# A change to a kernel

A Trainium2 kernel in raw Bass. Each change is traced through the code before it is run; then its result is given, and at the end why.

## The inputs

The reference program's inputs, by name, type and shape:

~~~text
x: float32 [6250, 256]
src: int32 [100000]
dst: int32 [100000]
edge_weight: float32 [100000]
L0_gnn_W_weight: float32 [256, 256]
L0_gnn_W_bias: float32 [256]
L0_ffn_W_ih: float32 [1024, 256]
L0_ffn_W_hh: float32 [1024, 256]
L0_ffn_b_ih: float32 [1024]
L0_ffn_b_hh: float32 [1024]
L0_ffn_W_lin: float32 [2, 256]
L0_ffn_b_lin: float32 [2]
L0_ffn_fw_att: float32 [1, 256]
L0_ffn_bw_att: float32 [1, 256]
~~~

## The kernel

This version passes the check below. Parts that the changes do not touch are left out, as marked.

~~~python
from contextlib import ExitStack
import concourse.bass as bass
from concourse import mybir
N, D, E = 6250, 256, 100000
P = 128
G4 = 4 * D
H = D // 2
EP = 125
EC = E // EP
EMPTY = 64 * P
SEGS, SEGL = 125, 50
NB = SEGL
# ... lines 13 to 21 left out
TIL = tuple(-(-(EP * CC * n + NB * (P - 1)) // P) for n in PORTIONS)
# ... lines 23 to 27 left out
RING = 16
HALF = 8
AHEAD = 4
HOTS = 8
PSR = 4
# ... lines 33 to 38 stand in the diff
OU = 10
EPS = 1e-5
CLOSED = -1.0e4
def build(nc, A, out, slow_sweeps=SEGS - 1, tol=TOL):
    f32, i32, u8 = mybir.dt.float32, mybir.dt.int32, mybir.dt.uint8
# ... lines 44 to 48 left out
    ds = bass.ds
    RMAX = bass.bass_isa.ReduceOp.max
    sup_d = nc.dram_tensor("support_scratch", [N, D], f32).ap()
    rec_d = [nc.dram_tensor(f"record_scratch{p}", [RROWS[p], 2 * BLK], f32).ap() for p in range(2)]
    xp_d = nc.dram_tensor("gate_input_scratch", [SEGL, P, XC], f32).ap()
    with ExitStack() as ctx:
# ... lines 55 to 58 left out
        def sem(name):
            return ctx.enter_context(nc.semaphore(name))
        big_a = sb("big_a", [P, NB, D])
        big_b = sb("big_b", [P, NB, D])
        big_c = sb("big_c", [P, NB, D])
        consts = sb("consts_sb", [P, 5, P])
        ident, iota, before, shift, ones = (consts[:, i, :] for i in range(5))
# ... lines 66 to 74 left out
        w_gnn = sb("w_gnn", [P, 2, D])
        b_gnn = sb("b_gnn", [P, D])
# ... lines 77 to 83 left out
        fw = sb("fw", [P, D])
        bw = sb("bw", [P, D])
# ... lines 86 to 102 left out
        stats = sb("stats", [P, NB, 6])
# ... lines 104 to 127 left out
        src_sb = at(flat_pr, 0, EP, EC, dt=i32)
        dst_sb = at(flat_pr, EC, EP, EC, dt=i32)
        bk = at(flat_pr, 2 * EC, EP, EC, dt=bf16)
        w_sb = at(late, 0, EP, EC)
# ... lines 132 to 150 left out
        masks = [at(flat_a, 0, EP, 25, BB, CC, dt=bf16), at(flat_c, 7296, EP, 10, BB, CC, dt=bf16),
                 at(flat_c, 0, EP, 5, BB, CC, dt=bf16)]
        def mask(k, n):
            home, first = (0, 0) if k < 25 else (1, 25) if k < 35 else (2, 35)
            return masks[home][:, k - first:k - first + n, :, :]
        ring = at(flat_a, 0, P, RING, D)
        slot_h = at(flat_a, 4096, EP, 2, P, CC, dt=bf16)
        col_h = at(flat_a, 6656, EP, 2, NPOS, CC, dt=bf16)
        col_v = at(flat_a, 7296, EP, 2, 6, NPOS, CC, dt=bf16)
        rect = at(flat_a, 11136, P, -(-TMAX // P), 2 * P)
        spread = at(flat_a, 0, CHUNKS, CHUNKS, 2, BB)
        pos_i, slot_i, line_i, grp_i = (at(flat_a, 7296 + i * EC, EP, EC, dt=i32) for i in range(4))
        from_b, row_b = (at(flat_a, 11136 + i * SIDE * GRP * BB, P, SIDE, GRP, BB) for i in range(2))
        pack_i, low_i = (at(flat_a, 7296 + i * TMAX, P, TMAX, dt=i32) for i in range(2))
        act_if = at(flat_c, 4096, P, 2, 2, SEGS)
        prods = at(flat_c, 4600, P, 2, 2, SEGS)
        act_g = at(flat_c, 5100, P, 2, SEGS)
        c_s = at(flat_c, 5350, P, 2, 2, SEGS)
        act_o = at(flat_c, 5850, P, 2, SEGS)
        act_c = at(flat_c, 6100, P, 2, SEGS)
        h_s = at(flat_c, 6350, P, 2, 2, SEGS)
# ... lines 172 to 174 left out
        run, diff, base, t_s, t_o, w_even, w_odd = (late[0:SEGS, i * D:(i + 1) * D] for i in range(7))
        weighed = (w_even, w_odd)
        own = big_a[0:SEGS, :, :]
        x1 = big_b[0:SEGS, :, :]
        gate_in = [pr[:, q, 0:XC].rearrange("p (c k) -> p c k", c=8) for q in range(2)]
        bank = [pb(f"bank{i}", [P, 512]) for i in range(8)]
# ... lines 181 to 183 left out
        load_s = sem("load_sources")
        load_e = sem("load_edges")
        load_x = sem("load_x")
# ... lines 187 to 209 left out
        gi_r = sem("block_rows_staged")
        rec_l = sem("records_loaded")
        turned = sem("records_transposed")
        unpacked = sem("records_unpacked")
        go = sem("gpsimd_may_issue")
# ... lines 215 to 220 stand in the diff
        oh_r = sem("onehot_ready")
        prod = sem("tile_product_done")
        added = sem("tile_added")
        var_r = sem("variance_ready")
        sq = sem("sqrt_done")
# ... lines 226 to 244 left out
        a_o = [sem(f"act_o_done{x}") for x in range(2)]
        a_c = [sem(f"tanh_c_done{x}") for x in range(2)]
        p_r = [sem(f"state_products_ready{x}") for x in range(2)]
        c_r = [sem(f"c_ready{x}") for x in range(2)]
        h_r = [sem(f"h_ready{x}") for x in range(2)]
# ... lines 250 to 260 left out
        o_v = sem("outputs_done")
        segt = sem("segment_totals_ready")
        segp = sem("segment_prefix_done")
        res = sem("result_ready")
# ... lines 265 to 284 stand in the diff
            sp.dma_start(fw[:], A["fw"].partition_broadcast(P)).then_inc(load_w, 16)
            sp.dma_start(bw[:], A["bw"].partition_broadcast(P)).then_inc(load_w, 16)
            for i, name in enumerate(("b_ih", "b_hh", "w_lin")):
                sp.dma_start(rows_8[8 * i:min(8 * i + 8, 20), :], A[name].rearrange("(c p) -> c p", p=P)
                             ).then_inc(load_w, 16)
            def store_support(t, q):
                sp.wait_ge(pr_r, t + 1)
                sp.dma_start(sup_d.rearrange("(k l) f -> k l f", l=SEGL)[:, t, :], pr[0:SEGS, q, 0:D]
# ... lines 293 to 305 left out
            for name, tile in (("w_ih", w_ih), ("w_hh", w_hh)):
                sp.dma_start(tile[:, :, :], A[name].rearrange("(k p) f -> p k f", p=P)).then_inc(load_w, 16)
            load_records(1)
            def store_gate_input(j, l, q):
                sp.wait_ge(xe_r[1], j + 1)
                row = l if isinstance(l, int) else sp.snap(l)
                sp.dma_start(xp_d[ds(row, 1), :, :].rearrange("o p n -> p (o n)"), pr[:, q, 0:XC]).then_inc(st2[q], 16)
            with sp.Fori(0, LEAD // 2) as it:
                for q in range(2):
                    store_gate_input(it * 2 + q, it * 2 + (SEGL - LEAD + q), q)
            with sp.Fori(LEAD // 2, SEGL // 2) as it:
                for q in range(2):
                    store_gate_input(it * 2 + q, it * 2 + (q - LEAD), q)
            def load_gate_input(u, l, q):
# ... lines 320 to 322 left out
                sp.dma_start(pr[:, q, 0:XC], xp_d[ds(row, 1), :, :].rearrange("o p n -> p (o n)")).then_inc(xp_l[q], 16)
            for q in range(2):
                sp.wait_ge(st2[q], 16 * (SEGL // 2))
            with sp.Fori(SEGL // 2, WARM // 2) as it:
                for q in range(2):
                    load_gate_input(it * 2 + q, it * 2 + (q - LEAD), q)
# ... lines 329 to 334 stand in the diff
                with sp.Fori(0, slow_sweeps) as sweep:
# ... lines 336 to 346 stand in the diff
            G.memset(nothing[:, 0:max(RROWS) // P * 2 * BLK], 0.0).then_inc(zeroed, 1)
            pool.wait_ge(rec_zero, 32)
            def add_blocks(p, k, q, rows, earlier_chunks):
                pool.wait_ge(evac, k + 3)
                if not isinstance(earlier_chunks, int) or earlier_chunks > 0:
                    pool.wait_ge(scat[1 - q], earlier_chunks)
                pool.sem_inc(go, 1)
                for g in range(GRP):
                    pool.indirect_dma_start(
                        out=rec_d[p], out_offset=bass.IndirectOffsetOnAxis(ap=rows(g), axis=0),
                        in_=stg_r[:, q, g, :], in_offset=None, compute_op=ALU.add).then_inc(scat[q], 16)
# ... lines 358 to 360 left out
            def gather_half(first, at_tile, q, count):
                pool.wait_ge(gst, at_tile + 1)
                pool.sem_inc(go, 1)
                for j in range(count):
                    s = (first + q * HALF + j) % RING
# ... lines 366 to 377 left out
            with pool.Fori(1, TIL[0] // RING) as it:
# ... lines 379 to 386 left out
            with pool.Fori(0, TIL[1] // RING) as it:
# ... lines 388 to 392 left out
            def output(j, n, q):
                w = weighed[q]
                pool.wait_ge(terms_r, n + 1)
                if not isinstance(n, int) or n > 0:
                    pool.wait_ge(o_v, n)
                G.tensor_tensor(t_s, run, diff, ALU.mult)
                G.tensor_tensor(t_o, w, bw[0:SEGS, :], ALU.mult).then_inc(step_t, 1)
                pool.wait_ge(step_t, n + 1)
                G.tensor_tensor(run, run, w, ALU.add)
                G.tensor_tensor(t_s, t_s, t_o, ALU.subtract).then_inc(step_s, 1)
                pool.wait_ge(step_s, n + 1)
                mine = own[:, ds(j, 1), :].rearrange("k l f -> k (l f)")
                G.tensor_tensor(mine, mine, t_s, ALU.add).then_inc(o_v, 1)
# ... lines 406 to 408 left out
            with pool.Fori(1, SEGL // 2) as it:
# ... lines 410 to 421 left out
        def _(act):
            act.wait_ge(load_c, 32)
            nc.scalar.copy(slot_iota[:], iota.rearrange("p (s o) -> p s o", o=1).broadcast_to([P, P, CC]))
            nc.scalar.copy(chunk_eye[:], ident[0:CHUNKS, 0:CHUNKS]).then_inc(iota_r, 1)
            def sqrt_var(n, nth):
                act.wait_ge(var_r, nth)
                nc.scalar.activation(tmp[0:SEGS, 0:n], var[0:SEGS, 0:n], ACT.Sqrt).then_inc(sq, 1)
            def copy_transposed(t, q, ready, used, out_ready, first=False, at_bank=0):
                act.wait_ge(ready, t + 1)
                if not first:
# ... lines 432 to 434 left out
            sqrt_var(NB, 1)
            for t in range(NB):
                copy_transposed(t, t % 2, xt_p, pj, xt_r, t < 2, 4 + t % 2)
            def stage_gather(tile0, q, count=HALF):
                nc.scalar.copy(stg_g[:, q, 0:count], row_of[:, ds(tile0, count)]).then_inc(gst, 1)
            def stage_rows(k, q, done):
                act.wait_ge(scat[q], done)
                nc.scalar.copy(stg_i[:, q, :], where_b[:, ds(k, 1), :].rearrange("p o g -> p (o g)")).then_inc(gi_r, 1)
# ... lines 443 to 446 left out
            with act.Fori(1, TIL[0] // RING) as it:
# ... lines 448 to 460 left out
            with act.Fori(1, TIL[1] // RING) as it:
# ... lines 462 to 468 left out
            def copy_input(j, q, first=False):
                copy_transposed(j, q, xt_p2, pj2[1], xt_r2, first, 6)
            def seed(u, q, w):
                if not isinstance(u, int) or u >= 2:
                    for x in range(2):
                        act.wait_ge(a_o[x], u - 1)
# ... lines 475 to 477 left out
            def seed_made(u, q, w):
                act.wait_ge(xe_r[0], u + 1)
                act.wait_ge(xe_r[1], u + 1)
                seed(u, q, w)
            def seed_loaded(u, pair, q, w):
                act.wait_ge(xp_l[q], pair * 16 - (SEGL // 2 * 16 - 16))
                seed(u, q, w)
            sqrt_var(LEAD, 2)
# ... lines 486 to 515 stand in the diff
            with act.Fori((LEAD - 2) // 2, MADE // 2 - 1) as it:
                for q in range(2):
                    step(it * 2 + q, q, it * 2 + (q + 3))
                    seed_made(it * 2 + (q + 2), q, 1)
            step(MADE - 2, 0, SEGL - 1)
            seed_made(MADE, 0, 1)
            step(MADE - 1, 1)
            seed_made(MADE + 1, 1, 1)
            with act.Fori(MADE // 2, (WARM - 2) // 2) as it:
# ... lines 525 to 536 stand in the diff
                with act.Fori(0, slow_sweeps) as sweep:
                    u0, m0 = sweep * SEGL + STEPS, sweep * (SEGL // 2) + STEPS // 2
                    for q in range(2):
                        seed_loaded(u0 + q, m0, q, 2)
                    act.sem_inc(ago, 1)
# ... lines 542 to 551 stand in the diff
            def link(ins):
                count[0] += 1
                ins.then_inc(v, 1)
                dve.wait_ge(v, count[0])
# ... lines 556 to 562 stand in the diff
            dve.wait_ge(load_c, 32)
            V.tensor_scalar(band[:], iota[:, 0:2 * CHUNKS], float(CHUNKS - 1), None, ALU.is_equal)
            V.memset(run_c[:, 0:1], 0.0)
            dve.wait_ge(iota_r, 1)
            wide = [EP, SIDE, BB, CC]
            for k in range(0, CHUNKS, SIDE):
                V.tensor_tensor(
                    mask(k, SIDE),
                    bk[:, k * CC:(k + SIDE) * CC].rearrange("p (k o c) -> p k o c", o=1, c=CC).broadcast_to(wide),
                    slot_iota[0:EP, 0:BB, :].rearrange("p (o b) c -> p o b c", o=1).broadcast_to(wide),
                    ALU.is_equal).then_inc(masked, 1)
            V.scalar_tensor_tensor(rank_b[:], ident, float(RANKED), before, ALU.mult, ALU.add)
            link(V.tensor_reduce(sums[:, 0:1], before, AX.X, ALU.add))
            V.tensor_scalar(block_no[:, 1:2], sums[:, 0:1], -1.0, float(2 * P - 1), ALU.mult, ALU.add)
            link(V.tensor_scalar(block_no[:, 0:1], sums[:, 0:1], -1.0, float(P - 1), ALU.mult, ALU.add))
            split = float(PORTIONS[0])
# ... lines 579 to 585 stand in the diff
            link(V.tensor_scalar(val[:, 2, :], part_i, float(P), None, ALU.mult))
            link(V.tensor_scalar(part_i, dst_sb, 7, None, ALU.arith_shift_right))
            V.tensor_scalar(val[:, 4, :], part_i, float(P * P), None, ALU.mult)
            link(V.tensor_copy(val[:, 1, :], w_sb))
            link(V.tensor_tensor(part_f, w_sb, val[:, 1, :], ALU.subtract))
# ... lines 591 to 594 left out
            link(V.tensor_tensor_scan(cum[:, 0:hb], bank[4][0:CHUNKS, 0:hb], w_sb[0:CHUNKS, 0:hb], 0.0,
                                      ALU.add, ALU.bypass))
            link(V.tensor_tensor_scan(cum[:, hb:], bank[5][0:CHUNKS, 0:hb], w_sb[0:CHUNKS, 0:hb],
                                      cum[:, hb - 1:hb], ALU.add, ALU.bypass))
# ... lines 599 to 607 left out
            link(V.tensor_scalar(wi, bank[6][0:CHUNKS, P:P + BB], float(P - 1), None, ALU.add))
            link(V.tensor_scalar(wi, wi, 7, None, ALU.arith_shift_right))
            link(V.tensor_copy(tiles_f, wi))
            link(V.tensor_tensor_scan(ends, tiles_f, tiles_f, 0.0, ALU.add, ALU.bypass))
            V.tensor_copy(pause[:], ones[:, 0:1]).then_inc(ends_r, 1)
            link(V.tensor_tensor(runs_f, ends, tiles_f, ALU.subtract))
            link(V.scalar_tensor_tensor(wi, runs_f, float(P), bank[6][0:CHUNKS, 0:BB], ALU.mult, ALU.add))
# ... lines 615 to 618 left out
            link(V.scalar_tensor_tensor(wi, runs_f, float(BLK - 1), cnt, ALU.add, ALU.add))
            link(V.tensor_scalar(wi, wi, 4, None, ALU.arith_shift_right))
            link(V.tensor_copy(cnt, wi))
            link(V.tensor_tensor_scan(first_b, cnt, cnt, 0.0, ALU.add, ALU.bypass))
            link(V.tensor_tensor(first_b, first_b, cnt, ALU.subtract))
            link(V.tensor_tensor(row_d, row_d, first_b, ALU.subtract))
            link(V.scalar_tensor_tensor(runs_f, first_b, float(BLK), runs_f, ALU.mult, ALU.add))
            link(V.tensor_tensor(runs_f, runs_f, run_c[:, 0:BB], ALU.subtract))
            per = [CHUNKS, BB, CC]
            link(V.tensor_tensor(base_i.rearrange("k (b c) -> k b c", c=CC), cum.rearrange("k (b c) -> k b c", c=CC),
                                 runs_f.rearrange("k (b o) -> k b o", o=1).broadcast_to(per), ALU.add))
# ... lines 630 to 639 left out
            def take_ranks(k):
                x = 2 * (k % 2)
                dve.wait_ge(rank_p, k + 1)
                for y in range(2):
                    ins = V.tensor_reduce(
                        posf2[y][:, k * CC:(k + 1) * CC],
                        bank[x + y][0:EP, 0:hb].rearrange("p (b c) -> p c b", c=CC), AX.X, ALU.max)
# ... lines 647 to 663 left out
            for k in range(0, CHUNKS, SIDE):
                V.tensor_tensor(
                    spread[:, k:k + SIDE, :, :].rearrange("p k x b -> p k (x b)"),
                    several(block_c[:].rearrange("p x b -> p (x b)"), SIDE),
                    ident[0:CHUNKS, k:k + SIDE].rearrange("p (k o) -> p k o", o=1).broadcast_to(
                        [CHUNKS, SIDE, 2 * BB]), ALU.mult).then_inc(spread_r, 1)
            LINKS = 9
            def moments(at, slot):
                V.bn_stats(stats[0:SEGS, slot, :], x1[:, at, :])
            def variances(n, at, then):
                then(V.memset(pause[:], 0.0))
                def rows(a):
                    return a[0:SEGS, 0:n]
                even, odd = stats[0:SEGS, 0:n, 1], stats[0:SEGS, 0:n, 4]
                V.tensor_tensor(rows(var), stats[0:SEGS, 0:n, 2], stats[0:SEGS, 0:n, 5], ALU.add)
                V.tensor_tensor(rows(tmp), even, odd, ALU.add)
                then(V.tensor_tensor(rows(sums), even, odd, ALU.subtract))
                V.tensor_scalar(mean[0:SEGS, at:at + n], rows(tmp), 0.5, None, ALU.mult)
                then(V.tensor_tensor(rows(sums), rows(sums), rows(sums), ALU.mult))
                then(V.scalar_tensor_tensor(rows(var), rows(sums), D / 4.0, rows(var), ALU.mult, ALU.add))
                V.tensor_scalar(rows(var), rows(var), 1.0 / D, EPS, ALU.mult, ALU.add).then_inc(var_r, 1)
            def scales(n, at, nth, then):
                def rows(a):
                    return a[0:SEGS, 0:n]
                dve.wait_ge(sq, nth)
                dve.sem_inc(dgo, 1)
                then(V.reciprocal(rows(sums), rows(tmp)))
                then(V.tensor_tensor(rows(tmp), rows(sums), rows(sums), ALU.mult))
                then(V.tensor_tensor(rows(tmp), rows(tmp), rows(var), ALU.mult))
                then(V.tensor_scalar(rows(tmp), rows(tmp), -0.5, 1.5, ALU.mult, ALU.add))
                then(V.tensor_tensor(rstd[0:SEGS, at:at + n], rows(sums), rows(tmp), ALU.mult))
            def normalise(t, q, row, ready, free, first=False):
                if not first:
                    dve.wait_ge(free, t - 1)
                V.tensor_scalar(xn[0:SEGS, q:q + 1, :], x1[:, ds(row, 1), :], mean[0:SEGS, ds(row, 1)],
                                rstd[0:SEGS, ds(row, 1)], ALU.subtract, ALU.mult).then_inc(ready, 1)
            def evacuate_support(t, q, first=False):
                dve.wait_ge(pj, t + 1)
                if not first:
                    dve.wait_ge(st0[q], 16 * (t // 2))
                V.tensor_tensor(pr[0:SEGS, q, 0:D], bank[6 + q][0:SEGS, 0:D], b_gnn[0:SEGS, :], ALU.add
                                ).then_inc(pr_r, 1)
            def rows_of_blocks(i):
# ... lines 707 to 711 left out
                numbers = block_no[:].rearrange("p (o g w) -> p o g w", o=1, w=1).broadcast_to(shape)
                link(V.tensor_tensor(from_b, numbers, got[:, :, 0:1, :].broadcast_to(shape), ALU.is_ge))
                ins = V.tensor_tensor(row_b, from_b, got[:, :, 1:2, :].broadcast_to(shape), ALU.mult)
# ... lines 715 to 717 left out
                V.tensor_tensor(where_b[:, i * SIDE:(i + 1) * SIDE, :], from_b[:, :, :, 0],
                                several(block_no[:], SIDE), ALU.add).then_inc(where_r, 1)
            def build(k, q):
                dve.wait_ge(permed, k + 1)
                s = slot_b[:, ds(k * CC, CC)]
                c = col_b[:, ds(k * CC, CC)]
                V.tensor_tensor(col_h[:, q, :, :], several(c, NPOS), slot_iota[0:EP, 0:NPOS, :], ALU.is_equal
                                ).then_inc(col_r, 1)
                V.tensor_tensor(slot_h[:, q, :, :], several(s, P), slot_iota[0:EP, :, :], ALU.is_equal)
                dve.wait_ge(col_r, k + 1)
                shape = [EP, 6, NPOS, CC]
                V.tensor_tensor(
                    col_v[:, q, :, :, :],
                    col_h[:, q, :, :].rearrange("p (o n) c -> p o n c", o=1).broadcast_to(shape),
                    val[:, :, ds(k * CC, CC)].rearrange("p k (o c) -> p k o c", o=1).broadcast_to(shape),
                    ALU.mult).then_inc(built, 1)
            def copy_records(k, q, done):
# ... lines 735 to 738 left out
                for g in range(GRP):
                    ins = V.tensor_reduce(stg_r[:, q, g, :].rearrange("p (r v) -> p v r", v=2), got[:, g],
                                          AX.X, ALU.add)
                ins.then_inc(evac, 1)
            def unpack(p):
# ... lines 744 to 747 left out
                    ins = V.tensor_copy(pack_i[:, i:i + n], bank[i // 512][:, 0:n])
                    V.tensor_copy(w_of[:, a + i:a + i + n], bank[2 + i // 512][:, 0:n])
                link(ins)
                V.tensor_scalar(low_i[:, 0:T], pack_i[:, 0:T], P - 1, None, ALU.bitwise_and)
                link(V.tensor_scalar(pack_i[:, 0:T], pack_i[:, 0:T], 7, None, ALU.arith_shift_right))
# ... lines 753 to 759 stand in the diff
            dve.sem_inc(permed, 2)
            dve.sem_inc(evac, 2)
            dve.sem_inc(added, PSR)
            build(0, 0)
# ... lines 764 to 766 left out
            scales(NB, 0, 1, link)
# ... lines 768 to 788 left out
            def onehot(t, s):
                dve.wait_ge(prod, t + (RING - HOTS + 1))
                V.tensor_scalar(oneh[:, s % HOTS, 0:SEGS], iota[:, 0:SEGS], src_of[:, ds(t, 1)], w_of[:, ds(t, 1)],
                                ALU.is_equal, ALU.mult).then_inc(oh_r, 1)
            def add_tile(t, s, at):
                dve.wait_ge(prod, t + (RING + 1))
                dve.wait_ge(added, t + PSR)
                V.tensor_tensor(at, at, bank[4 + s % PSR][0:SEGS, 0:D], ALU.add).then_inc(added, 1)
            def blocks(t, n):
                dve.reg_load(regs[0:n], table[0:1, ds(t, n)])
                return [dve.snap(r, min_val=0, max_val=(NB - 1) * D) for r in regs[0:n]]
            def tiles(p, t, offset, n):
                vals = blocks(t, n)
                for j in range(n):
# ... lines 803 to 805 left out
                    add_tile(t + j, s, acc[0:SEGS, ds(vals[j], D)])
            K0 = PORTIONS[0]
            def portion(p):
# ... lines 809 to 812 left out
                with dve.Fori(0, whole) as it:
# ... lines 814 to 827 left out
            def row_of_input(j):
                return j + (SEGL - LEAD) if j < LEAD else j - LEAD
            def normalise_input(j, q, row, first=False):
                normalise(j, q, row, xn_r2, xt_p2, first)
            def take_input(j, q, first=False):
                for x in range(2):
                    dve.wait_ge(pj2[x], j + 1)
                    if not first:
                        dve.wait_ge(seeded[x], j - 1)
                        dve.wait_ge(st2[q], j * 8 - q * 8)
                    b = bias[:, 4 * x:4 * x + 4].rearrange("p (c o) -> p c o", o=1).broadcast_to([P, 4, SEGS])
                    V.tensor_tensor(gate_in[q][:, 4 * x:4 * x + 4, 2:XW],
                                    bank[4 + x][:, 0:4 * SEGS].rearrange("p (c k) -> p c k", c=4), b, ALU.add
                                    ).then_inc(xe_r[x], 1)
            for i in range(LEAD):
                moments(SEGL - LEAD + i, i)
            variances(LEAD, SEGL - LEAD, link)
            dve.wait_ge(load_w, 16 * 8)
            V.memset(h_s[:, 0, 0, :], 0.0).then_inc(h_r[0], 1)
            V.memset(h_s[:, 0, 1, :], 0.0).then_inc(h_r[1], 1)
            V.memset(c_s[:, 0, :, :], 0.0)
            dve.wait_ge(small_t, 1)
# ... lines 850 to 885 stand in the diff
                    dve.wait_ge(o_v, n - 1)
                h = bank[7][0:SEGS, 0:2 * (P + 1)].rearrange("k (x f) -> k x f", x=2)[:, :, 0:P]
                V.tensor_scalar(gate[:, q:q + 1], bank[7][0:SEGS, P:P + 1], b_gap[:, 0:1], None, ALU.is_gt
                                ).then_inc(gate_r, 1)
                V.scalar_tensor_tensor(own[:, ds(j, 1), :].rearrange("k l (x f) -> k (l x) f", x=2), h, 2.0,
                                       x1[:, ds(j, 1), :].rearrange("k l (x f) -> k (l x) f", x=2), ALU.mult, ALU.add)
# ... lines 892 to 902 stand in the diff
                    take_input(it * 2 + (q + 2), q)
                    normalise_input(it * 2 + (q + 4), q, it * 2 + (q + 4 - LEAD))
            for q in range(2):
                chain(SEGL - 4 + q, q)
                take_input(SEGL - 2 + q, q)
            V.tensor_tensor(diff, fw[0:SEGS, :], bw[0:SEGS, :], ALU.subtract)
            V.memset(run, 0.0).then_inc(begun, 1)
# ... lines 910 to 913 left out
            V.tensor_tensor(back[1][:, 0:1], cols_8[:, 19:20], cols_8[:, 17:18], ALU.subtract).then_inc(anew, 1)
            with dve.Fori(SEGL // 2 - 1, WARM // 2) as it:
                for q in range(2):
                    chain(it * 2 + q, q)
# ... lines 918 to 930 stand in the diff
            link(V.tensor_tensor(gap[:, 1, :, :], c_s[:, 0, :, 0:SEGS - 1], start[:, 1, :, 1:SEGS], ALU.subtract))
# ... lines 932 to 942 stand in the diff
                    dve.wait_ge(h_r[1], u0 + (sweep + 1))
                    V.tensor_copy(gap[:, 0, :, :], h_s[:, 0, :, 0:SEGS - 1])
                    V.tensor_copy(gap[:, 1, :, :], c_s[:, 0, :, 0:SEGS - 1]).then_inc(kept, 1)
                    dve.wait_ge(kept, sweep + 1)
                    V.memset(run, 0.0)
                    V.memset(h_s[:, 0, :, 0:1], 0.0)
                    V.memset(c_s[:, 0, :, 0:1], 0.0)
                    V.tensor_copy(c_s[:, 0, :, 1:SEGS], gap[:, 1, :, :])
# ... lines 951 to 979 stand in the diff
            hb = BB * CC // 2
            for k in range(CHUNKS):
                if k % SIDE == 0:
                    pe.wait_ge(masked, k // SIDE + 1)
                m = mask(k, 1).rearrange("p k b c -> p (k b c)")
                for y in range(2):
                    ins = mm(bank[4 + y][0:CHUNKS, 0:hb], band[0:EP, CHUNKS - 1 - k:2 * CHUNKS - 1 - k],
# ... lines 987 to 990 left out
            mm(bank[6][0:CHUNKS, 0:BB], earlier, cnt, start=True, stop=True)
            mm(bank[6][0:CHUNKS, P:P + BB], same, cnt, start=True, stop=True).then_inc(runs, 1)
            pe.wait_ge(ends_r, 1)
            mm(bank[7][0:NB, 0:2], ends[:, 0:NB], leader, start=True, stop=True).then_inc(ends_t, 1)
            pe.wait_ge(base_r, 1)
            def ranks(k):
# ... lines 997 to 1000 left out
                pick = chunk_eye[:, k:k + 1].broadcast_to([CHUNKS, EP])
                for y in range(2):
                    part = slice(y * hb, (y + 1) * hb)
                    mm(bank[x + y][0:EP, 0:hb], rank_b[0:EP, 0:EP], m[:, part], start=True, stop=False)
                    mm(bank[x + y][0:EP, 0:hb], pick, low_b[:, part], start=False, stop=False)
                    ins = mm(bank[x + y][0:EP, 0:hb], pick, high_b[:, part], start=False, stop=True)
                ins.then_inc(rank_p, 1)
            for k in range(CHUNKS):
                ranks(k)
                if k == 0:
                    pe.wait_ge(ge_done, 1)
                    one = band[0:NB, CHUNKS - 1:CHUNKS]
                    mm(bank[4][0:1, 0:512], one, tile_ge[:, 0:512], start=True, stop=True)
                    mm(bank[5][0:1, 0:TILES - 512], one, tile_ge[:, 512:TILES], start=True, stop=True
                       ).then_inc(table_s, 1)
            for i in range(CHUNKS // SIDE):
# ... lines 1017 to 1019 left out
                mm(bank[6 + i % 2][:, 0:SIDE * 2 * BB], ones[0:CHUNKS, :],
                   spread[:, i * SIDE:(i + 1) * SIDE, :, :].rearrange("p k x b -> p (k x b)"), start=True, stop=True
                   ).then_inc(wide_p, 1)
            def transpose_rows(t, q, ready, copied, done, first=False, at_bank=0):
                pe.wait_ge(ready, t + 1)
                if not first:
                    pe.wait_ge(copied, t - 1)
# ... lines 1027 to 1030 left out
            def project_support(t, q, first=False):
                pe.wait_ge(xt_r, t + 1)
                if not first:
                    pe.wait_ge(pr_r, t - 1)
                for k in range(2):
                    ins = mm(bank[6 + q][0:SEGS, 0:D], xt[:, q, k, 0:SEGS], w_gnn[:, k, :], start=k == 0, stop=k == 1)
                ins.then_inc(pj, 1)
            def permute(k, q):
                pe.wait_ge(built, k + 1)
                pe.wait_ge(evac, k + 1)
                for c in range(CC):
                    ins = mm(bank[q][:, 0:6 * NPOS], slot_h[:, q, :, c],
# ... lines 1043 to 1056 left out
            pe.sem_inc(prod, RING)
# ... lines 1058 to 1066 left out
            def tile(t, s, nth):
                pe.wait_ge(oh_r, t + 1)
                pe.wait_ge(gat[s % RING], nth * 16)
# ... lines 1070 to 1102 left out
            def project_input(j, q, first=False):
                pe.wait_ge(xt_r2, j + 1)
                for x in range(2):
                    if not first:
                        pe.wait_ge(xe_r[x], j)
                    for c in range(4):
                        g = (4 * x + c) * P
                        for k in range(2):
                            ins = mm(bank[4 + x][:, c * SEGS:(c + 1) * SEGS], w_ih[:, k, g:g + P],
                                     xt[:, q, k, 0:SEGS], start=k == 0, stop=k == 1)
                    ins.then_inc(pj2[x], 1)
            def recur(u, q, extra=0):
                def product(k, x, c):
                    g = (4 * x + c) * P
                    return mm(bank[2 * q + x][:, c * SEGS:(c + 1) * SEGS], w_hh[:, k, g:g + P], h_s[:, q, k, :],
# ... lines 1118 to 1120 left out
                pe.wait_ge(h_r[0], u + (extra + 1))
# ... lines 1122 to 1125 left out
                pe.wait_ge(h_r[1], u + (extra + 1))
# ... lines 1127 to 1134 left out
            def turn_back(n, q):
                if not isinstance(n, int) or n > 0:
                    pe.wait_ge(terms_r, n)
                mm(bank[7][0:SEGS, 0:P + 1], h_s[:, q, 0, :], back[0], start=True, stop=True)
                mm(bank[7][0:SEGS, P:2 * P + 1], h_s[:, q, 1, :], back[1], start=False, stop=True,
# ... lines 1140 to 1145 left out
            with pe.Fori(0, SEGL // 2 - 2) as it:
# ... lines 1147 to 1155 left out
            with pe.Fori(SEGL // 2 - 1, WARM // 2) as it:
# ... lines 1157 to 1159 left out
            recur(WARM, 0)
            recur(WARM + 1, 1)
            turn_back(0, 1)
            with pe.Fori(1, SEGL // 2) as it:
                recur(it * 2 + WARM, 0)
                turn_back(it * 2 - 1, 0)
                recur(it * 2 + (WARM + 1), 1)
                turn_back(it * 2, 1)
# ... lines 1168 to 1173 stand in the diff
                with pe.Fori(0, slow_sweeps) as sweep:
                    u0, n0 = sweep * SEGL + STEPS, sweep * SEGL + SEGL
                    recur(u0, 0, sweep + 1)
                    recur(u0 + 1, 1, sweep + 1)
                    turn_back(n0, 1)
                    pe.sem_inc(pgo, 1)
                    with pe.Fori(1, SEGL // 2) as it:
                        u, n = sweep * SEGL + it * 2 + STEPS, sweep * SEGL + it * 2 + SEGL
                        recur(u, 0, sweep + 1)
                        turn_back(n - 1, 0)
                        recur(u + 1, 1, sweep + 1)
                        turn_back(n, 1)
# ... lines 1186 to 1194 stand in the diff
    from concourse.bass_utils import run_bass_kernel_spmd as run
    def gates_first(a):
        parts = a.reshape(4, 2, H, *a.shape[1:])
        return parts[[2, 0, 1, 3]].swapaxes(0, 1).reshape(a.shape)
    def edges(name, empty):
        laid = np.full(EP * EC, empty, a[name].dtype)
# ... lines 1201 to 1206 left out
    consts[2] = np.triu(np.ones((P, P)), 1)
    consts[3] = np.eye(P, k=1)
    consts[4] = 1.0
    arrays = {
        "x": a["x"], "src": edges("src", EMPTY), "dst": edges("dst", 0), "edge_weight": edges("edge_weight", 0),
# ... lines 1212 to 1214 left out
        "w_lin": a["L0_ffn_W_lin"].reshape(2 * D), "b_lin": a["L0_ffn_b_lin"],
        "fw": a["L0_ffn_fw_att"].reshape(D), "bw": a["L0_ffn_bw_att"].reshape(D),
# ... lines 1217 to 1222 left out
    out = nc.dram_tensor("out", (N, D), mybir.dt.float32, kind="ExternalOutput").ap()
    build(nc, aps, out)
    r = run(nc, [arrays], core_ids=[0])
    return r.results[0]["out"]
~~~

## The check

Each version is built for the chip and then run in the instruction-level simulator with its race detector on. The run must end, and the outputs must be finite and agree with the reference within bounds. A version can fail by a data race, a semaphore race, a deadlock, NaN or inf, wrong values, a read of memory that it has not written, or a refusal by the build. The simulator fills memory that was never written with NaN and refuses most reads of bytes that still belong to an earlier tile.

## Change 1, to the kernel above

~~~diff
--- before.py
+++ after.py
@@ -33,6 +33,7 @@
 WARM = 64
 FIFTIETH, FRACTION = 5243, 18
 LEAD = WARM - SEGL
+STATS = 8
 XW = SEGS + 2
 XC = 8 * XW
 TOL = 2.0 ** -19
@@ -215,6 +216,7 @@
         dgo = sem("vector_may_loop")
         pgo = sem("tensor_may_loop")
         ago = sem("scalar_may_loop")
+        sgo = sem("sync_may_end")
         gst = sem("gather_rows_staged")
         gat = [sem(f"gathered{i}") for i in range(RING)]
         ends_r = sem("bucket_ends_ready")
@@ -265,20 +267,31 @@
         out_s = sem("result_stored")
         block = ctx.enter_context(nc.Block())
         STEPS = WARM + SEGL
+        STORES = SEGL // OU * 32
+        def homes(x, far):
+            if far:
+                return (bank[4][:, x * 2 * SEGS:(x + 1) * 2 * SEGS].rearrange("p (c k) -> p c k", c=2),
+                        bank[5 + x][:, 0:SEGS])
+            return act_if[:, x, :, :], act_o[:, x, :]
         def scattered(n, q):
             return 2 * 16 * ((n + 1 - q) // 2)
+        PARTS = ((0, 112), (112, SEGS))
         @block.sync
         def _(sp):
-            sp.dma_start(src_sb, A["src"].rearrange("(p c) -> p c", p=EP)).then_inc(load_s, 16)
+            def load_edges_of(tile, name, loaded):
+                for a, b in PARTS:
+                    sp.dma_start(tile[a:b, :], A[name].rearrange("(p c) -> p c", p=EP)[a:b, :]).then_inc(loaded, 16)
+            load_edges_of(src_sb, "src", load_s)
             sp.dma_start(consts[:], A["consts"].rearrange("k p f -> p k f")).then_inc(load_c, 16)
-            sp.dma_start(w_sb, A["edge_weight"].rearrange("(p c) -> p c", p=EP)).then_inc(load_e, 16)
-            sp.dma_start(dst_sb, A["dst"].rearrange("(p c) -> p c", p=EP)).then_inc(load_e, 16)
+            load_edges_of(w_sb, "edge_weight", load_e)
+            load_edges_of(dst_sb, "dst", load_e)
             sp.dma_start(tile_iota, A["tile_iota"][0:TMAX].partition_broadcast(NB)).then_inc(load_c, 16)
             sp.wait_ge(zeroed, 1)
             for p in range(2):
                 sp.dma_start(rec_d[p].rearrange("(p a) k -> p (a k)", p=P),
                              nothing[:, 0:RROWS[p] // P * 2 * BLK]).then_inc(rec_zero, 16)
-            sp.dma_start(x1, A["x"].rearrange("(k l) f -> k l f", l=SEGL)).then_inc(load_x, 16)
+            for a, b in PARTS:
+                sp.dma_start(x1[a:b, :, :], A["x"].rearrange("(k l) f -> k l f", l=SEGL)[a:b, :, :]).then_inc(load_x, 16)
             sp.dma_start(w_gnn[:, :, :], A["w_gnn"].rearrange("(k p) f -> p k f", p=P)).then_inc(load_g, 16)
             sp.dma_start(b_gnn[:], A["b_gnn"].partition_broadcast(P)).then_inc(load_g, 16)
             sp.dma_start(b_lin[:], A["b_lin"].partition_broadcast(SEGS)).then_inc(load_w, 16)
@@ -329,6 +342,13 @@
             with sp.Fori(WARM // 2, STEPS // 2) as it:
                 for q in range(2):
                     load_gate_input(it * 2 + q, it * 2 + (q - WARM), q)
+            def store_result(nth):
+                for i in range(SEGL // OU):
+                    sp.wait_ge(res, nth * (SEGL // OU) + i + 1)
+                    for a, b in PARTS:
+                        sp.dma_start(out.rearrange("(k l) f -> k l f", l=SEGL)[a:b, i * OU:(i + 1) * OU, :],
+                                     own[a:b, i * OU:(i + 1) * OU, :]).then_inc(out_s, 16)
+            store_result(0)
             sp.wait_ge(flg, 1)
             ok = sp.value_load(flag[0:1, 0:1], min_val=0, max_val=1)
             with sp.If(ok == 0):
@@ -336,11 +356,10 @@
                     with sp.Fori(0, SEGL // 2) as it:
                         for q in range(2):
                             load_gate_input(sweep * SEGL + it * 2 + (STEPS + q), it * 2 + q, q)
-            for i in range(SEGL // OU):
-                sp.wait_ge(res, i + 1)
-                sp.dma_start(out.rearrange("(k l) f -> k l f", l=SEGL)[:, i * OU:(i + 1) * OU, :],
-                             own[:, i * OU:(i + 1) * OU, :]).then_inc(out_s, 16)
-            sp.wait_ge(out_s, 16 * (SEGL // OU))
+                store_result(1)
+                sp.wait_ge(out_s, STORES * 2)
+                sp.sem_inc(sgo, 1)
+            sp.wait_ge(out_s, STORES)
         @block.gpsimd
         def _(pool):
             G = nc.gpsimd
@@ -486,30 +505,40 @@
             copy_input(0, 0, True)
             copy_input(1, 1, True)
             copy_input(2, 0)
-            sqrt_var(SEGL - LEAD, 3)
             act.preload_act_table_set("sigmoid_and_others")
             act.wait_ge(bits, 1)
             seed_made(0, 0, 0)
             seed_made(1, 1, 0)
-            def gates(u, q, x):
+            def gates(u, q, x, far):
                 g = bank[2 * q + x]
+                i_f, o_g = homes(x, far)
                 act.wait_ge(g_r[x], u + 1)
-                nc.scalar.activation(act_if[:, x, :, :], g[:, SEGS:3 * SEGS].rearrange("p (c k) -> p c k", c=2),
+                nc.scalar.activation(i_f, g[:, SEGS:3 * SEGS].rearrange("p (c k) -> p c k", c=2),
                                      ACT.Sigmoid).then_inc(a_if[x], 1)
                 nc.scalar.activation(act_g[:, x, :], g[:, 0:SEGS], ACT.Tanh).then_inc(a_g[x], 1)
-                nc.scalar.activation(act_o[:, x, :], g[:, 3 * SEGS:4 * SEGS], ACT.Sigmoid).then_inc(a_o[x], 1)
+                nc.scalar.activation(o_g, g[:, 3 * SEGS:4 * SEGS], ACT.Sigmoid).then_inc(a_o[x], 1)
             def tanh_c(u, q, x):
                 act.wait_ge(c_r[x], u + 1)
                 nc.scalar.activation(act_c[:, x, :], c_s[:, 1 - q, x, :], ACT.Tanh).then_inc(a_c[x], 1)
-            def step(u, q, copied=None):
-                gates(u, q, 0)
+            def step(u, q, copied=None, far=False):
+                gates(u, q, 0, far)
                 tanh_c(u, q, 0)
-                gates(u, q, 1)
+                gates(u, q, 1, far)
                 if copied is not None:
                     copy_input(copied, 1 - q)
                 tanh_c(u, q, 1)
             MADE = SEGL - 2
-            with act.Fori(0, (LEAD - 2) // 2) as it:
+            with act.Fori(0, STATS // 2) as it:
+                for q in range(2):
+                    step(it * 2 + q, q, it * 2 + (q + 3))
+                    seed_made(it * 2 + (q + 2), q, 0)
+            step(STATS, 0, STATS + 3)
+            sqrt_var(SEGL - LEAD, 3)
+            act.preload_act_table_set("sigmoid_and_others")
+            seed_made(STATS + 2, 0, 0)
+            step(STATS + 1, 1, STATS + 4)
+            seed_made(STATS + 3, 1, 0)
+            with act.Fori(STATS // 2 + 1, (LEAD - 2) // 2) as it:
                 for q in range(2):
                     step(it * 2 + q, q, it * 2 + (q + 3))
                     seed_made(it * 2 + (q + 2), q, 0)
@@ -525,12 +554,15 @@
                 for q in range(2):
                     step(it * 2 + q, q)
                     seed_loaded(it * 2 + (q + 2), it + 1, q, 1)
-            with act.Fori((WARM - 2) // 2, STEPS // 2 - 1) as it:
-                for q in range(2):
-                    step(it * 2 + q, q)
+            for q in range(2):
+                step(WARM - 2 + q, q)
+                seed_loaded(WARM + q, WARM // 2, q, 2)
+            with act.Fori(WARM // 2, STEPS // 2 - 1) as it:
+                for q in range(2):
+                    step(it * 2 + q, q, far=True)
                     seed_loaded(it * 2 + (q + 2), it + 1, q, 2)
             for q in range(2):
-                step(STEPS - 2 + q, q)
+                step(STEPS - 2 + q, q, far=True)
             act.wait_ge(flg, 1)
             ok = act.value_load(flag[0:1, 0:1], min_val=0, max_val=1)
             with act.If(ok == 0):
@@ -542,10 +574,10 @@
                     with act.Fori(0, SEGL // 2 - 1) as it:
                         u, m = sweep * SEGL + it * 2 + STEPS, sweep * (SEGL // 2) + it + STEPS // 2
                         for q in range(2):
-                            step(u + q, q)
+                            step(u + q, q, far=True)
                             seed_loaded(u + (q + 2), m + 1, q, 2)
                     for q in range(2):
-                        step(u0 + (SEGL - 2 + q), q)
+                        step(u0 + (SEGL - 2 + q), q, far=True)
         @block.vector
         def _(dve):
             count = [0]
@@ -556,7 +588,7 @@
             V = nc.vector
             def several(a, n):
                 return a.rearrange("p (o c) -> p o c", o=1).broadcast_to([a.shape[0], n, a.shape[1]])
-            dve.wait_ge(load_s, 16)
+            dve.wait_ge(load_s, 32)
             link(V.tensor_scalar(bk_i, src_sb, float(FIFTIETH), None, ALU.mult))
             link(V.tensor_scalar(slot_of, bk_i, FRACTION, None, ALU.arith_shift_right))
             link(V.scalar_tensor_tensor(bk, slot_of, -float(SEGL), src_sb, ALU.mult, ALU.add))
@@ -579,7 +611,7 @@
             link(V.tensor_scalar(first_p, block_no[0:CHUNKS, 0:1], split, None, ALU.is_lt))
             link(V.tensor_scalar(same, iota[0:CHUNKS, 0:CHUNKS], split, first_p, ALU.is_lt, ALU.is_equal))
             link(V.tensor_tensor(earlier, same, before[0:CHUNKS, 0:CHUNKS], ALU.mult))
-            dve.wait_ge(load_e, 32)
+            dve.wait_ge(load_e, 64)
             dve.wait_ge(rec_zero, 32)
             link(V.tensor_copy(val[:, 0, :], slot_of))
             link(V.tensor_scalar(part_i, dst_sb, P - 1, None, ALU.bitwise_and))
@@ -753,7 +785,7 @@
                 V.tensor_copy(row_of[:, a:a + T], pack_i[:, 0:T]).then_inc(unpacked, 1)
                 link(V.tensor_copy(src_of[:, a:a + T], low_i[:, 0:T]))
                 dve.wait_ge(unpacked, p + 1)
-            dve.wait_ge(load_x, 16)
+            dve.wait_ge(load_x, 32)
             for b in range(NB):
                 moments(b, b)
             variances(NB, 0, link)
@@ -850,36 +882,24 @@
             link(V.tensor_copy(cols_8[:], bank[7][:, 0:20]))
             V.tensor_tensor(bias[:], cols_8[:, 0:8], cols_8[:, 8:16], ALU.add)
             scales(LEAD, SEGL - LEAD, 2, link)
-            first_rest = 0
-            def more_moments(n):
-                for i in range(first_rest, first_rest + n):
-                    moments(i, i)
-                return first_rest + n
             normalise_input(0, 0, row_of_input(0), True)
             normalise_input(1, 1, row_of_input(1), True)
-            first_rest = more_moments(4)
             normalise_input(2, 0, row_of_input(2))
-            first_rest = more_moments(8)
             take_input(0, 0, True)
             normalise_input(3, 1, row_of_input(3))
-            first_rest = more_moments(10)
             take_input(1, 1, True)
-            first_rest = more_moments(SEGL - LEAD - first_rest)
-            variances(SEGL - LEAD, 0, link)
-            scales(SEGL - LEAD, 0, 3, link)
-            def chain(u, q):
+            def chain(u, q, far=False):
                 for x in range(2):
+                    i_f, o_g = homes(x, far)
+                    kept_c = i_f[:, 1, :] if far else prods[:, x, 1, :]
                     dve.wait_ge(a_if[x], u + 1)
-                    V.tensor_tensor(prods[:, x, 1, :], c_s[:, q, x, :], act_if[:, x, 1, :], ALU.mult)
+                    V.tensor_tensor(kept_c, i_f[:, 1, :], c_s[:, q, x, :], ALU.mult)
                     dve.wait_ge(a_g[x], u + 1)
-                    V.tensor_tensor(prods[:, x, 0, :], act_g[:, x, :], act_if[:, x, 0, :], ALU.mult
-                                    ).then_inc(p_r[x], 1)
+                    V.tensor_tensor(prods[:, x, 0, :], i_f[:, 0, :], act_g[:, x, :], ALU.mult).then_inc(p_r[x], 1)
                     dve.wait_ge(p_r[x], u + 1)
-                    V.tensor_tensor(c_s[:, 1 - q, x, :], prods[:, x, 0, :], prods[:, x, 1, :], ALU.add
-                                    ).then_inc(c_r[x], 1)
+                    V.tensor_tensor(c_s[:, 1 - q, x, :], kept_c, prods[:, x, 0, :], ALU.add).then_inc(c_r[x], 1)
                     dve.wait_ge(a_c[x], u + 1)
-                    V.tensor_tensor(h_s[:, 1 - q, x, :], act_o[:, x, :], act_c[:, x, :], ALU.mult
-                                    ).then_inc(h_r[x], 1)
+                    V.tensor_tensor(h_s[:, 1 - q, x, :], o_g, act_c[:, x, :], ALU.mult).then_inc(h_r[x], 1)
             def terms(n, j, q):
                 dve.wait_ge(back_r, n + 1)
                 if not isinstance(n, int) or n >= 2:
@@ -892,11 +912,27 @@
                 dve.wait_ge(gate_r, n + 1)
                 V.tensor_scalar(weighed[q].rearrange("k (x f) -> k x f", x=2), h, gate[:, q:q + 1], None, ALU.mult
                                 ).then_inc(terms_r, 1)
-            with dve.Fori(0, (LEAD - 4) // 2) as it:
+            rest = SEGL - LEAD
+            def moments_of(first, n):
+                for i in range(n):
+                    V.bn_stats(stats[0:SEGS, ds(first + i, 1), :].rearrange("p o k -> p (o k)"),
+                               x1[:, ds(first + i, 1), :].rearrange("p o f -> p (o f)"))
+            with dve.Fori(0, STATS // 2) as it:
                 for q in range(2):
                     chain(it * 2 + q, q)
                     take_input(it * 2 + (q + 2), q)
                     normalise_input(it * 2 + (q + 4), q, it * 2 + (q + 4 + SEGL - LEAD))
+                    moments_of(it * (2 * rest // STATS) + q * (rest // STATS), rest // STATS)
+            for i in range(rest // STATS * STATS, rest):
+                moments(i, i)
+            variances(rest, 0, link)
+            chain(STATS, 0)
+            take_input(STATS + 2, 0)
+            normalise_input(STATS + 4, 0, row_of_input(STATS + 4))
+            chain(STATS + 1, 1)
+            take_input(STATS + 3, 1)
+            normalise_input(STATS + 5, 1, row_of_input(STATS + 5))
+            scales(rest, 0, 3, link)
             with dve.Fori((LEAD - 4) // 2, SEGL // 2 - 2) as it:
                 for q in range(2):
                     chain(it * 2 + q, q)
@@ -918,13 +954,13 @@
             dve.wait_ge(h_r[1], WARM + 1)
             V.tensor_copy(start[:, 0, :, :], h_s[:, 0, :, :])
             V.tensor_copy(start[:, 1, :, :], c_s[:, 0, :, :])
-            chain(WARM, 0)
-            chain(WARM + 1, 1)
+            chain(WARM, 0, True)
+            chain(WARM + 1, 1, True)
             terms(0, 0, 0)
             with dve.Fori(1, SEGL // 2) as it:
-                chain(it * 2 + WARM, 0)
+                chain(it * 2 + WARM, 0, True)
                 terms(it * 2 - 1, it * 2 - 1, 1)
-                chain(it * 2 + (WARM + 1), 1)
+                chain(it * 2 + (WARM + 1), 1, True)
                 terms(it * 2, it * 2, 0)
             dve.wait_ge(h_r[1], STEPS + 1)
             V.tensor_tensor(gap[:, 0, :, :], h_s[:, 0, :, 0:SEGS - 1], start[:, 0, :, 1:SEGS], ALU.subtract)
@@ -932,11 +968,25 @@
             V.tensor_reduce(gmax[:], gap.rearrange("p s x k -> p (s x k)"), AX.X, ALU.max,
                             apply_absolute_value=True).then_inc(gapd, 1)
             terms(SEGL - 1, SEGL - 1, 1)
+            def finish(nth):
+                dve.wait_ge(segp, nth + 1)
+                link(V.tensor_tensor(base, bank[5][0:SEGS, D:2 * D], bw[0:SEGS, :], ALU.mult))
+                link(V.tensor_tensor(t_s, bank[5][0:SEGS, 0:D], diff, ALU.mult))
+                link(V.tensor_tensor(base, base, t_s, ALU.add))
+                for i in range(SEGL // OU):
+                    part_o = own[:, i * OU:(i + 1) * OU, :]
+                    V.tensor_tensor(part_o, part_o, base.rearrange("k (o f) -> k o f", o=1).broadcast_to(
+                        [SEGS, OU, D]), ALU.add).then_inc(res, 1)
+            dve.wait_ge(o_v, SEGL)
+            dve.sem_inc(segt, 1)
+            finish(0)
             dve.wait_ge(gapa, 1)
             V.tensor_scalar(flag[:], gall[0:1, :], tol, None, ALU.is_le).then_inc(flg, 1)
             dve.wait_ge(flg, 1)
             ok = dve.value_load(flag[0:1, 0:1], min_val=0, max_val=1)
             with dve.If(ok == 0):
+                dve.wait_ge(out_s, STORES)
+                dve.sem_inc(dgo, 1)
                 with dve.Fori(0, slow_sweeps) as sweep:
                     u0, n0 = sweep * SEGL + STEPS, sweep * SEGL + SEGL
                     dve.wait_ge(o_v, n0)
@@ -951,29 +1001,20 @@
                     for x in range(2):
                         V.tensor_copy(h_s[:, 0, x, 1:SEGS], gap[:, 0, x, :]).then_inc(h_r[x], 1)
                     dve.wait_ge(h_r[1], u0 + (sweep + 2))
-                    chain(u0, 0)
-                    chain(u0 + 1, 1)
+                    chain(u0, 0, True)
+                    chain(u0 + 1, 1, True)
                     terms(n0, 0, 0)
                     dve.sem_inc(dgo, 1)
                     with dve.Fori(1, SEGL // 2) as it:
                         u, n = sweep * SEGL + it * 2 + STEPS, sweep * SEGL + it * 2 + SEGL
-                        chain(u, 0)
+                        chain(u, 0, True)
                         terms(n - 1, it * 2 - 1, 1)
-                        chain(u + 1, 1)
+                        chain(u + 1, 1, True)
                         terms(n, it * 2, 0)
                     terms(n0 + (SEGL - 1), SEGL - 1, 1)
                 dve.wait_ge(o_v, SEGL * (slow_sweeps + 1))
-                dve.sem_inc(dgo, 1)
-            dve.wait_ge(o_v, SEGL)
-            dve.sem_inc(segt, 1)
-            dve.wait_ge(segp, 1)
-            V.tensor_tensor(base, bank[5][0:SEGS, D:2 * D], bw[0:SEGS, :], ALU.mult)
-            link(V.tensor_tensor(t_s, bank[5][0:SEGS, 0:D], diff, ALU.mult))
-            link(V.tensor_tensor(base, base, t_s, ALU.add))
-            for i in range(SEGL // OU):
-                part_o = own[:, i * OU:(i + 1) * OU, :]
-                V.tensor_tensor(part_o, part_o, base.rearrange("k (o f) -> k o f", o=1).broadcast_to([SEGS, OU, D]),
-                                ALU.add).then_inc(res, 1)
+                dve.sem_inc(segt, 1)
+                finish(1)
         @block.tensor
         def _(pe):
             mm = nc.tensor.matmul
@@ -1168,6 +1209,11 @@
             for x in range(2):
                 pe.wait_ge(h_r[x], STEPS + 1)
             turn_back(SEGL - 1, 0)
+            def prefix(nth):
+                pe.wait_ge(segt, nth + 1)
+                mm(bank[5][0:SEGS, 0:D], before[0:SEGS, 0:SEGS], run, start=True, stop=True)
+                mm(bank[5][0:SEGS, D:2 * D], ones[0:SEGS, 0:SEGS], run, start=True, stop=True).then_inc(segp, 1)
+            prefix(0)
             pe.wait_ge(flg, 1)
             ok = pe.value_load(flag[0:1, 0:1], min_val=0, max_val=1)
             with pe.If(ok == 0):
@@ -1186,9 +1232,7 @@
                     for x in range(2):
                         pe.wait_ge(h_r[x], u0 + (sweep + SEGL + 2))
                     turn_back(n0 + (SEGL - 1), 0)
-            pe.wait_ge(segt, 1)
-            mm(bank[5][0:SEGS, 0:D], before[0:SEGS, 0:SEGS], run, start=True, stop=True)
-            mm(bank[5][0:SEGS, D:2 * D], ones[0:SEGS, 0:SEGS], run, start=True, stop=True).then_inc(segp, 1)
+                prefix(1)
 def kernel(**inputs):
     import numpy as np
     import concourse.bacc as bacc
~~~

### Trace

1. Diff in order.
- `STATS = 8`; semaphore `sgo`.
- `STORES = SEGL // OU * 32` = 160. `homes` maps far steps to banks 4, 5 and 6.
- Loads of src, weight, dst and x are split into partitions 0..111 and 112..124. The matching waits become 32, 64 and 32.
- `store_result(0)` moves ahead of the flag. `store_result(1)` sits inside the If with `sgo`.
- ScalarE: `gates` and `step` take `far`. `sqrt_var(..., 3)` moves to after step 8. The loops are cut at 8, 10 and 64.
- VectorE: the remaining moments move into the first `Fori`. `variances` and `scales` move after it. `chain` takes `far`. `finish(nth)` is new.
- TensorE: `prefix(nth)` replaces the tail products.

2. Split loads. `load_s` receives 2 × 16 = 32 and the wait is 32. `load_e` receives 4 × 16 = 64, waited at 64. `load_x` receives 32, waited at 32. Each wait asks for every issued increment, so a partial sum cannot satisfy it. On the shared-semaphore hazard, the Trainium skill's DMA page says only the full count means all data landed; the full counts are used here. Ranges 0:112 and 112:125 cover 125 partitions. Other waits on these semaphores, if any, are in left-out lines.

3. Do far steps collide in PSUM? For x = 0, ScalarE writes bank 4 columns 0..249 and bank 5. For x = 1 it writes bank 4 columns 250..499 and bank 6. The danger is ScalarE writing bank 4 for x = 1 while VectorE still reads bank 4 for x = 0. VectorE's last bank 4 access for x = 0 is the add that reads `kept_c` and increments `c_r[0]`. ScalarE runs `tanh_c(u, q, 0)`, which waits `c_r[x], u + 1`, before `gates(u, q, 1, far)`. That orders them. VectorE's read of `o_g` for x = 0 is in bank 5, while ScalarE then writes banks 4 and 6. For the next step, `tanh_c(u, q, 1)` has waited on `c_r[1]`, and `g_r` depends on TensorE's `h_r` waits, so banks 5 and 6 have been read.

4. Who held banks 4 to 6 before step 64? `take_input` ends at j = 49, beside chain 47. `copy_input` from bank 6 ends likewise. ScalarE's first far write is at u = 64, whose `g_r` follows `h_r` of chain 63. This is ordered. Far begins at 64 on both engines: ScalarE's `Fori(WARM // 2, ...)` and VectorE's `chain(WARM, 0, True)`.

5. Operand legality. The PSUM page allows VectorE one tensor input from PSUM. `kept_c` takes `i_f[:, 1, :]` (PSUM) and `c_s` (SBUF). The add takes `kept_c` (PSUM) and `prods` (SBUF). h takes `o_g` (PSUM) and `act_c` (SBUF). Each has one, all fp32, and the in-place multiply matches element for element. The add's read of `kept_c` follows a wait on `p_r`, raised by the later instruction of the same in-order engine.

6. Tail. `finish(0)` waits `segp` 1, which needs `segt` 1, which needs `o_v` 50. TensorE issues `turn_back(SEGL - 1, 0)` before `prefix(0)`, so the chain closes with no cycle. Bank 5 is free then, because the last chain's h has read it. On the slow path ScalarE writes bank 5 only after `flg`, which VectorE raises after `finish(0)`. `own` is rewritten only after `dve.wait_ge(out_s, STORES)`: 5 × 2 × 16 = 160, all of the first stores. The second stores wait `res` 6..10, which only `finish(1)` raises. The final counts reach 320 inside the If.

7. ScalarE's early schedule. The loop `it` = 0..3 runs steps 0..7, copies 3..10 and seeds 2..9. Then come step 8 with copy 11, sqrt on `var_r` 3, seed 10, step 9 with copy 12, and seed 11. `Fori(5, 6)` does steps 10 and 11, copies 13 and 14, and seeds 12 and 13. VectorE's loop does chains 0..7, takes 2..9 and normalises 4..11. It then does variances, chain 8, take 10, normalise 12, chain 9, take 11, normalise 13 and scales. Copy 12 needs normalise 12, which precedes scales. Copy 14 needs normalise 14, which follows scales, and scales needs only the sqrt after step 8. No cycle. `tmp` and `var` are untouched by chain, take and normalise between the two.

8. Do the dynamic moments cover rows 0..35? `rest = SEGL - LEAD` = 50 - 14 = 36. The call is `moments_of(it * (2 * rest // STATS) + q * (rest // STATS), rest // STATS)`. `rest // STATS` = 4. `2 * rest // STATS` evaluates left to right: 72 // 8 = 9, not 8. By trip:
- it = 0: rows 0..3 and 4..7.
- it = 1: first = 9, rows 9..12 and 13..16.
- it = 2: first = 18, rows 18..21 and 22..25.
- it = 3: first = 27, rows 27..30 and 31..34.

The remainder loop `range(rest // STATS * STATS, rest)` is 32..35. Rows 8, 17 and 26 are never computed.

9. What do slots 8, 17 and 26 hold when `variances(rest, 0, link)` reads `stats[0:SEGS, 0:n, ...]`? Slot 8 was last written by `moments(SEGL - LEAD + i, i)` with i = 8, the moments of row 44. Slots 17 and 26 were last written by the first pass, `for b in range(NB): moments(b, b)`, before the aggregation. The second pass exists because x1 has changed since; the accumulation lines are partly left out. All are finite and written, so neither NaN nor an unwritten read arises.

10. Does anything refresh these rows later? `scales(rest, 0, 3, link)` derives `rstd` for rows 0..35 from the same `var`. `normalise_input` for j = 22, 31 and 40 uses `mean` and `rstd` of rows 8, 17 and 26. The printed lines have no other writer. Three of fifty steps of every segment receive wrongly normalised input, which feeds the recurrence, h, the gates and the running sums. Row 8 uses another row's mean and deviation outright. The replaced code ran `more_moments` over every row 0..35.

11. Weighing. The bank sharing in far steps closes through `c_r`, and the early stores close through `out_s`. The stride of 9 against blocks of 4 + 4 is certain on every schedule. It gives finite, misnormalised rows 8, 17 and 26. The forecast is wrong values; the only doubt is whether the bounds are loose enough to hide the shift.

Verdict before the run: it gives wrong values (chance of passing: 5 in 100).

### Result

The version failed with a data race.

~~~text
RaceCondition: Single-core race (core 0)
WRITE(stats) without proper synchronization with prior op WRITE(stats) which is DVE instruction #2500, but this WRITE is only synchronized with DVE instructions through #2494.
Prior Instruction I-3913 : DVE BNStats out=[dt.float32@stats_set:R[DVE_tmp_3926][[300, 125], [1, 6]]] in=[dt.float32@big_b_set:R[DVE_tmp_3920][[12800, 125], [1, 256]]] 
Current Instruction I-3960 : DVE BNStats out=[dt.float32@stats_set+192:[[300, 125], [1, 6]]] in=[dt.float32@big_b_set+8192:[[12800, 125], [1, 256]]] 
~~~

## Trying a fix

Step 8 found the fault: stride 9. At `it` = 3, `q` = 1 the loop writes `stats` slots 31..34; the message's offset 192 is slot 32 (8192 / 256 in `big_b`), rewritten by `moments(i, i)` while synchronized only through #2494, not #2500. The stride must be 8.

~~~diff
--- before.py
+++ after.py
@@ -923,5 +923,5 @@
                     take_input(it * 2 + (q + 2), q)
                     normalise_input(it * 2 + (q + 4), q, it * 2 + (q + 4 + SEGL - LEAD))
-                    moments_of(it * (2 * rest // STATS) + q * (rest // STATS), rest // STATS)
+                    moments_of(it * (rest // STATS * 2) + q * (rest // STATS), rest // STATS)
             for i in range(rest // STATS * STATS, rest):
                 moments(i, i)
~~~

With a stride of 8 the loop covers slots 0..31 once each and the remainder loop covers 32..35, so no slot is written twice and rows 8, 17 and 26 are no longer skipped. Counts and semaphores stay as they were. The remaining risk is a second fault behind this one: the far steps in banks 4 to 6 and the early stores come after the point where the run stopped, and left-out lines touch them. Their printed ordering holds. Chance of passing: 82 in 100.

The patched version passed the check.

The run confirms that the stride was the fault and that the far steps, split loads and early stores pass with it mended; the patched version was not run on a chip. The patch cures the fault: this pass over rows 0..35 writes no slot twice, and rows 8, 17 and 26 get their moments. It adds no wait and gives up no overlap or part of the change. The printed code shows no other place with this slip.

## Why change 1 failed

The deciding rule comes from the message: on VectorE, a later write that overlaps an earlier one on the same engine needs a wait or an explicit drain that covers the earlier one. Before the change `first_rest` handed each row to `moments` once, so this pass had no second write to order.

The duplicate writes carry the same values from the same `x1` row, so their order alone would likely do no harm. The skipped rows would still harm a chip run, because they keep old statistics (not run).

The trace in hindsight. Step 8 found the faulty expression and listed both facts: "rows 27..30 and 31..34" and a remainder loop over 32..35. It looked only for missing rows and never intersected the two sets. `moments` and `moments_of` carry no `link`, and no wait stands between the last dynamic block and the static loop, so the printed code showed the unordered overlap.

Steps 9 and 10 followed the skipped rows to wrong values, and step 11 ranked that result first without asking whether the race detector would stop the run earlier. It does, at the first static write, before `variances(rest, 0, link)` reads anything.

The recount of the stride in step 8 and the slot contents in step 9 hold. The wrong normalisation is real in the code but was not reached by the check, and the patched version does not have it.

To carry over. When a loop of fixed-size blocks with computed starts is followed by a remainder loop, list every index written and check for overlaps as well as gaps. An overlap of writes with no wait between them can be reported as a race as soon as the second write is reached, and here that came before the gap could show as wrong values.
